# A change to a kernel

A Trainium2 kernel in raw Bass. Each change is traced through the code before it is run; then its result is given, and at the end why.

## The kernel

This version passes the check below.

~~~python
from contextlib import ExitStack
import concourse.bass as bass
from concourse import mybir
F32 = mybir.dt.float32
F32R = mybir.dt.float32r
U32 = mybir.dt.uint32
ALU = mybir.AluOpType
ACT = mybir.ActivationFunctionType
AX_X = mybir.AxisListType.X
P = 128
D = 16
BANK = 512
MB = BANK // P
RING = 5
ACT_CREDIT = 3
DVE_CREDIT = 2
FOLD_CREDIT = 2
PREP = 4
def build(nc, dense_ctx, ids, tables, W_top1, b_top1, W_top2, b_top2, W_top3, W1, b1, W2, b2, eye, out):
    B, DC = dense_ctx.shape
    S, M, _ = W1.shape
    NB = B // P
    SHIFTS = (M + 1) // 2
    PAIRS = SHIFTS * M
    CH = 7
    CK = (PAIRS + CH - 1) // CH
    EXT = M + SHIFTS - 1
    NG = (M + MB - 1) // MB
    H1, H2 = W_top1.shape[1], W_top2.shape[1]
    act_banks = [q for q in range(NG) if q % RING % 2 == 0]
    dve_banks = [q for q in range(NG) if q % RING % 2 == 1]
    NA, NV = len(act_banks), len(dve_banks)
    assert (S, NG, NA, NV, D) == (P, 2 * RING, 6, 4, 16)
    def fields(q):
        return range(MB * q, min(MB * q + MB, M))
    with ExitStack() as ctx:
        def sb(name, shape, dt=F32):
            return ctx.enter_context(nc.sbuf_tensor(name, shape, dt))
        def sem(name):
            return ctx.enter_context(nc.semaphore(name))
        y_bank = ctx.enter_context(nc.psum_tensor("y_bank", [P, RING, BANK], F32))
        turn_bank = ctx.enter_context(nc.psum_tensor("turn_bank", [P, 2, BANK], F32))
        x1_bank = ctx.enter_context(nc.psum_tensor("x1_bank", [P, BANK], F32))
        ident = sb("ident", [P, P])
        idx = sb("idx", [P, M], U32)
        emb = sb("emb", [P, M * D])
        x0 = sb("x0", [P, D // 4, 4, EXT])
        pairs = sb("pairs", [P, 2, CH * CK])
        pairs_t = sb("pairs_t", [P, 2, CH, 2 * P])
        w1_ext = sb("w1_ext", [P, EXT, EXT])
        w1_fold = sb("w1_fold", [P, CH * CK])
        w1_t = sb("w1_t", [P, CH, S])
        w2_raw = sb("w2_raw", [P, P, M])
        w2_high = sb("w2_high", [P, M * S], F32R)
        w2_low = sb("w2_low", [P, M * S], F32R)
        b1_col = sb("b1_col", [P, 1])
        b2_row = sb("b2_row", [P, S])
        x1_full = sb("x1_full", [P, D, P])
        x1_high = sb("x1_high", [P, 2, 2 * P], F32R)
        x1_low = sb("x1_low", [P, 2, 2 * P], F32R)
        scaled = sb("scaled", [P, 2, NA, BANK])
        pool_sum = sb("pool_sum", [P, 2, BANK])
        mac = sb("mac", [P, 2, 2 * S])
        fold4 = sb("fold4", [P, BANK])
        fold2 = sb("fold2", [P, 2 * S])
        fold1 = sb("fold1", [P, S])
        p2_part = sb("p2_part", [P, S])
        p1_all = sb("p1_all", [P, B])
        p2_all = sb("p2_all", [P, NB * S])
        p2_t = sb("p2_t", [P, B])
        dense = sb("dense", [P, NB, DC])
        dense_t = sb("dense_t", [P, B])
        wt1 = sb("wt1", [P, 3, H1])
        wt2 = sb("wt2", [P, H1 // P, H2])
        wt3 = sb("wt3", [P, H2 // P])
        bt1 = sb("bt1", [P, H1 // P])
        bt2 = sb("bt2", [P, H2 // P])
        h1 = sb("h1", [P, H1 // P, BANK])
        h2 = sb("h2", [P, H2 // P, BANK])
        y_row = sb("y_row", [1, B])
        ids_in = sem("ids_in")
        ident_in = sem("ident_in")
        w1_in = sem("w1_in")
        w2_in = sem("w2_in")
        small_in = sem("small_in")
        gathered = sem("gathered")
        w1_step = sem("w1_step")
        w1_turned = sem("w1_turned")
        w1_copied = sem("w1_copied")
        w2_turned = sem("w2_turned")
        w2_rounded = sem("w2_rounded")
        w2_split = sem("w2_split")
        dense_turned = sem("dense_turned")
        dense_copied = sem("dense_copied")
        staged = sem("staged")
        paired = sem("paired")
        turned = sem("turned")
        evacuated = sem("evacuated")
        l1_done = sem("l1_done")
        x1_rounded = sem("x1_rounded")
        x1_split = sem("x1_split")
        y_for_act = sem("y_for_act")
        y_for_dve = sem("y_for_dve")
        act_scaled = sem("act_scaled")
        mac_done = sem("mac_done")
        dve_read = sem("dve_read")
        pool_added = sem("pool_added")
        fold_step = sem("fold_step")
        folded = sem("folded")
        p1_reduced = sem("p1_reduced")
        p2_turned = sem("p2_turned")
        p2_copied = sem("p2_copied")
        top_sum = sem("top_sum")
        top_act = sem("top_act")
        y_out = sem("y_out")
        block = ctx.enter_context(nc.Block())
        @block.sync
        def _(sp):
            sp.dma_start(idx[:, :], ids[0:P, :]).then_inc(ids_in, 16)
            sp.dma_start(w1_ext[:, 0:M, 0:M], W1).then_inc(w1_in, 16)
            sp.dma_start(ident[:, :], eye).then_inc(ident_in, 16)
            sp.dma_start(w2_raw[:, :, :], W2).then_inc(w2_in, 16)
            small = [
                (b1_col[:, :], b1.rearrange("(s o) -> s o", o=1)),
                (b2_row[:, :], b2.rearrange("(o s) -> o s", o=1).to_broadcast([P, S])),
                (dense[:, :, :], dense_ctx.rearrange("(t p) c -> p t c", p=P)),
                (wt1[:, 0:2, :], W_top1[0:2 * P, :].rearrange("(c p) n -> p c n", p=P)),
                (wt1[0:DC, 2, :], W_top1[2 * P:2 * P + DC, :]),
                (wt2[:, :, :], W_top2.rearrange("(c p) n -> p c n", p=P)),
                (wt3[:, :], W_top3.rearrange("(c p) o -> p (c o)", p=P)),
                (bt1[:, :], b_top1.rearrange("(c p) -> p c", p=P)),
                (bt2[:, :], b_top2.rearrange("(c p) -> p c", p=P)),
            ]
            with nc.allow_non_contiguous_dma(reason="a few hundred bias and W_top3 elements"):
                for dst, src in small:
                    sp.dma_start(dst, src).then_inc(small_in, 16)
            with sp.Fori(0, NB - 1, 1) as i:
                sp.wait_ge(gathered, i * (16 * M) + 16 * M)
                sp.dma_start(idx[:, :], ids[bass.ds(i * P + P, P), :]).then_inc(ids_in, 16)
            sp.wait_ge(top_act, 2 * (H1 // P + H2 // P + 1))
            sp.dma_start(out.rearrange("b o -> o b"), y_row[:, :]).then_inc(y_out, 16)
            sp.wait_ge(y_out, 16)
        SMALL = 16 * 9
        @block.gpsimd
        def _(pool):
            def gather(f):
                pool.indirect_dma_start(emb[:, f * D:(f + 1) * D], None, tables[f],
                                        bass.IndirectOffsetOnAxis(ap=idx[:, f:f + 1], axis=0)).then_inc(gathered, 16)
            def products(i, t):
                i, t = (i + 1, t - D) if t >= D else (i, t)
                g, dd = t // 4, t % 4
                pool.wait_ge(staged, i * 8 + (2 * g + 2))
                if not (isinstance(i, int) and i == 0 and t < 2):
                    pool.wait_ge(turned, i * (2 * D) + (2 * t - 2))
                base = x0[:, g, dd, 0:M]
                near = base.unsqueeze(1).to_broadcast([P, SHIFTS, M])
                far = bass.AP(base.tensor, base.offset, [list(base.ap[0]), [1, SHIFTS], [1, M]])
                dst = pairs[:, t % 2, 0:PAIRS].rearrange("p (k h) -> p k h", h=M)
                pool.tensor_tensor(dst, near, far, ALU.mult).then_inc(paired, 1)
            def add_first(i, t):
                pool.wait_ge(act_scaled, i * (NA * D) + (NA * t + 2 + ACT_CREDIT))
                pool.wait_ge(folded, i * D + (t - 1 + FOLD_CREDIT))
                pool.tensor_tensor(pool_sum[:, t % 2, :], scaled[:, t % 2, 0, :], scaled[:, t % 2, 1, :],
                                   ALU.add).then_inc(pool_added, 1)
            FIRST, LAST = 1, 9
            share = [M * n // (LAST - FIRST + 1) for n in range(LAST - FIRST + 2)]
            def body(i, last=False):
                for t in range(D):
                    if not last and t == FIRST:
                        pool.wait_ge(staged, i * 8 + 8)
                        pool.wait_ge(ids_in, i * 16 + 32)
                    if not (last and t + PREP >= D):
                        products(i, t + PREP)
                    if not last and FIRST <= t <= LAST:
                        for f in range(share[t - FIRST], share[t - FIRST + 1]):
                            gather(f)
                    add_first(i, t)
            pool.wait_ge(ids_in, 16)
            for f in range(M):
                gather(f)
            pool.wait_ge(w1_step, 1)
            for t in range(PREP):
                products(0, t)
            with pool.Fori(0, NB - 1, 1) as i:
                body(i)
            body(NB - 1, last=True)
        @block.tensor
        def _(pe):
            def turn(i, t, half):
                i, t = (i + 1, t - D) if t >= D else (i, t)
                if half == 0:
                    pe.wait_ge(paired, i * D + (t + 1))
                if not (isinstance(i, int) and i == 0 and t == 0):
                    pe.wait_ge(evacuated, i * (2 * D) + (2 * t - 1 + half))
                chunks = range(0, 4) if half == 0 else range(4, CH)
                for n, c in enumerate(chunks):
                    mm = pe.transpose(turn_bank[0:CK, half, n * P:(n + 1) * P],
                                      pairs[:, t % 2, c * CK:(c + 1) * CK], ident[:, :])
                mm.then_inc(turned, 1)
            def layer1(i, pair, c):
                i, pair = (i + 1, pair - D // 2) if pair >= D // 2 else (i, pair)
                if c == 0:
                    pe.wait_ge(evacuated, i * (2 * D) + (4 * pair + 4))
                    if not (isinstance(i, int) and i == 0 and pair == 0):
                        pe.wait_ge(x1_rounded, i * (D // 2) + pair)
                mm = pe.matmul(x1_bank[:, 0:2 * P], w1_t[0:CK, c, :], pairs_t[0:CK, pair % 2, c, :],
                               start=(c == 0), stop=(c == CH - 1))
                if c == CH - 1:
                    mm.then_inc(l1_done, 1)
            def layer2(i, t, q):
                bank, n = q % RING, S * len(fields(q))
                if q == 0 and t % 2 == 0:
                    pe.wait_ge(x1_split, i * (D // 2) + (t // 2 + 1))
                if q in act_banks:
                    pe.wait_ge(act_scaled, i * (NA * D) + (NA * t + act_banks.index(q) + 1))
                else:
                    pe.wait_ge(dve_read, i * (NV * D) + (NV * t + dve_banks.index(q) + 1))
                cols = slice(MB * S * q, MB * S * q + n)
                high = x1_high[:, t // 2 % 2, t % 2 * P:(t % 2 + 1) * P]
                low = x1_low[:, t // 2 % 2, t % 2 * P:(t % 2 + 1) * P]
                dst = y_bank[:, bank, 0:n]
                pe.matmul(dst, low, w2_high[:, cols], start=True, stop=False)
                pe.matmul(dst, high, w2_low[:, cols], start=False, stop=False)
                mm = pe.matmul(dst, high, w2_high[:, cols], start=False, stop=True)
                mm.then_inc(y_for_act if q in act_banks else y_for_dve, 1)
            BEHIND = [
                {0: ("l1", 0), 1: ("turn", 0), 2: ("l1", 1), 4: ("l1", 2), 5: ("turn", 1), 7: ("l1", 3)},
                {0: ("l1", 4), 1: ("l1", 5), 2: ("l1", 6), 5: ("turn", 0), 7: ("turn", 1)},
            ]
            def body(i, last=False):
                for t in range(D):
                    for q in range(NG):
                        layer2(i, t, q)
                        what, n = BEHIND[t % 2].get(q, (None, 0))
                        if what == "l1" and not (last and t // 2 + 1 >= D // 2):
                            layer1(i, t // 2 + 1, n)
                        if what == "turn" and not (last and t + PREP >= D):
                            turn(i, t + PREP, n)
            pe.wait_ge(ident_in, 16)
            pe.wait_ge(w2_in, 16)
            for q in range(NG):
                if q >= RING:
                    pe.wait_ge(w2_split, q - RING + 1)
                for n, m in enumerate(fields(q)):
                    mm = pe.transpose(y_bank[:, q % RING, n * P:(n + 1) * P], w2_raw[:, :, m], ident[:, :])
                mm.then_inc(w2_turned, 1)
            pe.wait_ge(w1_step, 6)
            for c in range(CH):
                mm = pe.transpose(turn_bank[0:CK, c // 4, c % 4 * P:(c % 4 + 1) * P],
                                  w1_fold[:, c * CK:(c + 1) * CK], ident[:, :])
            mm.then_inc(w1_turned, 1)
            pe.wait_ge(small_in, SMALL)
            for half in range(2):
                if half:
                    pe.wait_ge(dense_copied, 1)
                for n in range(NB // 2):
                    mm = pe.transpose(x1_bank[0:DC, n * P:(n + 1) * P], dense[:, half * NB // 2 + n, :], ident[:, :])
                mm.then_inc(dense_turned, 1)
            pe.wait_ge(w1_copied, 1)
            for t in range(PREP):
                turn(0, t, 0)
                turn(0, t, 1)
            pe.wait_ge(dense_copied, 2)
            for c in range(CH):
                layer1(0, 0, c)
            pe.wait_ge(w2_split, NG)
            with pe.Fori(0, NB - 1, 1) as i:
                body(i)
            body(NB - 1, last=True)
            pe.wait_ge(folded, NB * D + FOLD_CREDIT)
            for half in range(2):
                for n in range(NB // 2):
                    b = half * NB // 2 + n
                    mm = pe.transpose(turn_bank[:, half, n * P:(n + 1) * P], p2_all[:, b * S:(b + 1) * S], ident[:, :])
                mm.then_inc(p2_turned, 1)
            pe.wait_ge(p1_reduced, NB)
            pe.wait_ge(act_scaled, NB * NA * D + ACT_CREDIT)
            step = 0
            for half in range(2):
                rows = slice(half * BANK, (half + 1) * BANK)
                pe.wait_ge(p2_copied, half + 1)
                for c in range(H1 // P):
                    if step >= RING:
                        pe.wait_ge(top_act, step - RING + 1)
                    dst = y_bank[:, step % RING, :]
                    cols = slice(c * P, (c + 1) * P)
                    pe.matmul(dst, wt1[:, 0, cols], p1_all[:, rows], start=True, stop=False)
                    pe.matmul(dst, wt1[0:DC, 2, cols], dense_t[0:DC, rows], start=False, stop=False)
                    pe.matmul(dst, wt1[:, 1, cols], p2_t[:, rows], start=False, stop=True).then_inc(top_sum, 1)
                    step += 1
                pe.wait_ge(top_act, step)
                for c in range(H2 // P):
                    for k in range(H1 // P):
                        mm = pe.matmul(y_bank[:, step % RING, :], wt2[:, k, c * P:(c + 1) * P], h1[:, k, :],
                                       start=(k == 0), stop=(k == H1 // P - 1))
                    mm.then_inc(top_sum, 1)
                    step += 1
                pe.wait_ge(top_act, step)
                for k in range(H2 // P):
                    mm = pe.matmul(y_bank[0:1, step % RING, :], wt3[:, k:k + 1], h2[:, k, :],
                                   start=(k == 0), stop=(k == H2 // P - 1))
                mm.then_inc(top_sum, 1)
                step += 1
        @block.scalar
        def _(act):
            def scale(i, t, a):
                q = act_banks[a]
                if a == 0:
                    act.wait_ge(folded, i * D + (t - 1 + FOLD_CREDIT))
                act.wait_ge(y_for_act, i * (NA * D) + (NA * t + a + 1))
                for n, m in enumerate(fields(q)):
                    ins = act.activation(scaled[:, t % 2, a, n * S:(n + 1) * S], y_bank[:, q % RING, n * S:(n + 1) * S],
                                         ACT.Copy, scale=x0[:, t // 4, t % 4, m:m + 1])
                ins.then_inc(act_scaled, 1)
            def evacuate(i, t, half):
                i, t = (i + 1, t - D) if t >= D else (i, t)
                act.wait_ge(turned, i * (2 * D) + (2 * t + half + 1))
                if t % 2 == 0 and half == 0 and not (isinstance(i, int) and i == 0 and t < 4):
                    act.wait_ge(l1_done, i * (D // 2) + (t // 2 - 1))
                c0, c1 = (0, 4) if half == 0 else (4, CH)
                act.activation(pairs_t[0:CK, t // 2 % 2, c0:c1, t % 2 * P:(t % 2 + 1) * P],
                               turn_bank[0:CK, half, 0:(c1 - c0) * P].rearrange("p (c n) -> p c n", n=P),
                               ACT.Copy).then_inc(evacuated, 1)
            def first_maps(i, pair):
                i, pair = (i + 1, pair - D // 2) if pair >= D // 2 else (i, pair)
                act.wait_ge(l1_done, i * (D // 2) + (pair + 1))
                if pair == 0 and not (isinstance(i, int) and i == 0):
                    act.wait_ge(p1_reduced, i)
                act.activation(x1_full[:, 2 * pair:2 * pair + 2, :],
                               x1_bank[:, 0:2 * P].rearrange("p (d n) -> p d n", n=P),
                               ACT.Relu, bias=b1_col[:, 0:1])
                act.activation(x1_high[:, pair % 2, :], x1_bank[:, 0:2 * P],
                               ACT.Relu, bias=b1_col[:, 0:1]).then_inc(x1_rounded, 1)
            BEHIND = [
                {1: ("evacuate", 0), 3: ("evacuate", 1)},
                {1: ("maps", 0), 3: ("evacuate", 0), 4: ("evacuate", 1)},
            ]
            def body(i, last=False):
                for t in range(D):
                    for a in range(NA):
                        scale(i, t, a)
                        what, n = BEHIND[t % 2].get(a, (None, 0))
                        if what == "maps" and not (last and t // 2 + 1 >= D // 2):
                            first_maps(i, t // 2 + 1)
                        if what == "evacuate" and not (last and t + PREP >= D):
                            evacuate(i, t + PREP, n)
            act.sem_inc(act_scaled, ACT_CREDIT)
            for q in range(NG):
                act.wait_ge(w2_turned, q + 1)
                n = S * len(fields(q))
                act.activation(w2_high[:, MB * S * q:MB * S * q + n], y_bank[:, q % RING, 0:n],
                               ACT.Copy).then_inc(w2_rounded, 1)
            act.wait_ge(w1_turned, 1)
            act.activation(w1_t[0:CK, 0:4, :], turn_bank[0:CK, 0, :].rearrange("p (c n) -> p c n", n=P), ACT.Copy)
            act.activation(w1_t[0:CK, 4:CH, :], turn_bank[0:CK, 1, 0:(CH - 4) * P].rearrange("p (c n) -> p c n", n=P),
                           ACT.Copy).then_inc(w1_copied, 1)
            act.wait_ge(small_in, SMALL)
            for half in range(2):
                act.wait_ge(dense_turned, half + 1)
                act.activation(dense_t[0:DC, half * BANK:(half + 1) * BANK], x1_bank[0:DC, :],
                               ACT.Copy).then_inc(dense_copied, 1)
            for t in range(PREP):
                evacuate(0, t, 0)
                evacuate(0, t, 1)
            first_maps(0, 0)
            with act.Fori(0, NB - 1, 1) as i:
                body(i)
            body(NB - 1, last=True)
            for half in range(2):
                act.wait_ge(p2_turned, half + 1)
                act.activation(p2_t[:, half * BANK:(half + 1) * BANK], turn_bank[:, half, :],
                               ACT.Copy).then_inc(p2_copied, 1)
            step = 0
            for half in range(2):
                for c in range(H1 // P):
                    act.wait_ge(top_sum, step + 1)
                    act.activation(h1[:, c, :], y_bank[:, step % RING, :], ACT.Relu,
                                   bias=bt1[:, c:c + 1]).then_inc(top_act, 1)
                    step += 1
                for c in range(H2 // P):
                    act.wait_ge(top_sum, step + 1)
                    act.activation(h2[:, c, :], y_bank[:, step % RING, :], ACT.Relu,
                                   bias=bt2[:, c:c + 1]).then_inc(top_act, 1)
                    step += 1
                act.wait_ge(top_sum, step + 1)
                act.activation(y_row[:, half * BANK:(half + 1) * BANK], y_bank[0:1, step % RING, :],
                               ACT.Copy).then_inc(top_act, 1)
                step += 1
        @block.vector
        def _(dve):
            def macs(i, t, v, part):
                i, t = (i + 1, t - D) if t >= D else (i, t)
                q = dve_banks[v]
                if part == 0:
                    dve.wait_ge(y_for_dve, i * (NV * D) + (NV * t + v + 1))
                for n in (2 * part, 2 * part + 1):
                    m = MB * q + n
                    src = y_bank[:, q % RING, n * S:(n + 1) * S]
                    dst = mac[:, t % 2, n % 2 * S:(n % 2 + 1) * S]
                    x = x0[:, t // 4, t % 4, m:m + 1]
                    if v == 0 and n == 1:
                        ins = dve.tensor_scalar(dst, src, x, None, ALU.mult)
                    else:
                        if n == 1:
                            dve.wait_ge(dve_read, i * (NV * D) + (NV * t + v + DVE_CREDIT))
                        elif v or n:
                            dve.wait_ge(mac_done, i * (3 * NV * D) + (3 * NV * t + 3 * v + max(n - 1, 0)))
                        first = b2_row[:, :] if v == 0 and n == 0 else dst
                        ins = dve.scalar_tensor_tensor(out=dst, in0=src, scalar=x, in1=first,
                                                       op0=ALU.mult, op1=ALU.add)
                    if n < 3:
                        ins.then_inc(mac_done, 1)
                    else:
                        ins.then_inc(dve_read, 1)
            def fold(i, t, step):
                mine = scaled[:, t % 2]
                done = NA * t + ACT_CREDIT
                if step:
                    dve.wait_ge(fold_step, i * (7 * D) + (7 * t + step))
                if step == 0:
                    dve.wait_ge(act_scaled, i * (NA * D) + (done + 4))
                    dve.tensor_tensor(fold4[:, :], mine[:, 2, :], mine[:, 3, :], ALU.add).then_inc(fold_step, 1)
                elif step == 1:
                    dve.wait_ge(act_scaled, i * (NA * D) + (done + 5))
                    dve.tensor_tensor(fold4[:, :], fold4[:, :], mine[:, 4, :], ALU.add).then_inc(fold_step, 1)
                elif step == 2:
                    n = S * len(fields(NG - 1))
                    dve.wait_ge(act_scaled, i * (NA * D) + (done + 6))
                    dve.tensor_tensor(fold4[:, 0:n], fold4[:, 0:n], mine[:, 5, 0:n], ALU.add).then_inc(fold_step, 1)
                elif step == 3:
                    dve.wait_ge(pool_added, i * D + (t + 1))
                    dve.tensor_tensor(fold4[:, :], fold4[:, :], pool_sum[:, t % 2, :], ALU.add).then_inc(fold_step, 1)
                elif step == 4:
                    dve.tensor_tensor(fold2[:, :], fold4[:, 0:2 * S], fold4[:, 2 * S:4 * S], ALU.add).then_inc(fold_step, 1)
                elif step == 5:
                    dve.wait_ge(dve_read, i * (NV * D) + (NV * t + NV + DVE_CREDIT))
                    dve.tensor_tensor(fold2[:, :], fold2[:, :], mac[:, t % 2, :], ALU.add).then_inc(fold_step, 1)
                elif step == 6:
                    dve.tensor_tensor(fold1[:, :], fold2[:, 0:S], fold2[:, S:2 * S], ALU.add).then_inc(fold_step, 1)
                elif t == 0:
                    dve.tensor_scalar(p2_part[:, :], fold1[:, :], 0.0, None, ALU.max).then_inc(folded, 1)
                else:
                    dve.wait_ge(folded, i * D + (t + FOLD_CREDIT))
                    dst = p2_part[:, :] if t < D - 1 else p2_all[:, bass.ds(i * S, S)]
                    dve.scalar_tensor_tensor(out=dst, in0=fold1[:, :], scalar=0.0, in1=p2_part[:, :],
                                             op0=ALU.max, op1=ALU.add).then_inc(folded, 1)
            def stage(g):
                src = emb[:, :].rearrange("p (m d) -> p d m", d=D)[:, 4 * g:4 * g + 4, :]
                dve.tensor_copy(x0[:, g, :, 0:M], src).then_inc(staged, 1)
                dve.tensor_copy(x0[:, g, :, M:EXT], src[:, :, 0:EXT - M]).then_inc(staged, 1)
            def low_part(i, pair):
                i, pair = (i + 1, pair - D // 2) if pair >= D // 2 else (i, pair)
                dve.wait_ge(x1_rounded, i * (D // 2) + (pair + 1))
                full = x1_full[:, 2 * pair:2 * pair + 2, :].rearrange("p d n -> p (d n)")
                dve.tensor_tensor(x1_low[:, pair % 2, :], full, x1_high[:, pair % 2, :].bitcast(F32),
                                  ALU.subtract).then_inc(x1_split, 1)
            def body(i, last=False):
                stage(3)
                for t in range(D):
                    for step in range(8):
                        if not (last and t == D - 1):
                            macs(i, t + 1, step // 2, step % 2)
                        fold(i, t, step)
                        if step == 5 and t % 2 == 0 and not (last and t == D - 2):
                            low_part(i, t // 2 + 1)
                    if not last and 10 <= t <= 12:
                        if t == 10:
                            dve.wait_ge(gathered, i * (16 * M) + 32 * M)
                        stage(t - 10)
                    if t == D - 3:
                        dve.tensor_reduce(p1_all[:, bass.ds(i * P, P)], x1_full[:, :, :].rearrange("p d n -> p n d"),
                                          AX_X, ALU.add).then_inc(p1_reduced, 1)
            dve.sem_inc(dve_read, DVE_CREDIT)
            dve.sem_inc(folded, FOLD_CREDIT)
            dve.memset(pairs[:, :, PAIRS:CH * CK], 0.0).then_inc(w1_step, 1)
            dve.memset(w1_fold[:, PAIRS:CH * CK], 0.0).then_inc(w1_step, 1)
            dve.wait_ge(w1_in, 16)
            W = EXT - M
            dve.tensor_copy(w1_ext[:, 0:M, M:EXT], w1_ext[:, 0:M, 0:W]).then_inc(w1_step, 1)
            dve.tensor_copy(w1_ext[:, M:EXT, 0:M], w1_ext[:, 0:W, 0:M]).then_inc(w1_step, 1)
            flat = w1_ext[:, 0, 0:M]
            part = list(flat.ap[0])
            over = bass.AP(flat.tensor, flat.offset + 1, [part, [1, SHIFTS - 1], [EXT + 1, M]])
            under = bass.AP(flat.tensor, flat.offset + EXT, [part, [EXT, SHIFTS - 1], [EXT + 1, M]])
            diag = bass.AP(flat.tensor, flat.offset, [part, [EXT + 1, M]])
            dve.tensor_copy(w1_fold[:, 0:M], diag).then_inc(w1_step, 1)
            dve.wait_ge(w1_step, 4)
            dve.tensor_tensor(w1_fold[:, M:PAIRS].rearrange("p (k h) -> p k h", h=M), over, under,
                              ALU.add).then_inc(w1_step, 1)
            dve.wait_ge(small_in, SMALL)
            for q in range(NG):
                dve.wait_ge(w2_rounded, q + 1)
                n = S * len(fields(q))
                cols = slice(MB * S * q, MB * S * q + n)
                dve.tensor_tensor(w2_low[:, cols], y_bank[:, q % RING, 0:n], w2_high[:, cols].bitcast(F32),
                                  ALU.subtract).then_inc(w2_split, 1)
            dve.wait_ge(gathered, 16 * M)
            for g in range(3):
                stage(g)
            low_part(0, 0)
            for step in range(8):
                macs(0, 0, step // 2, step % 2)
            with dve.Fori(0, NB - 1, 1) as i:
                body(i)
            body(NB - 1, last=True)
_TABLES = [f"tbl_{n}" for n in range(39)]
_INS = (["dense_ctx", "ids"] + _TABLES + ["W_top1", "b_top1", "W_top2", "b_top2", "W_top3",
        "L0_rec_W1", "L0_rec_b1", "L0_rec_W2", "L0_rec_b2"])
def kernel(**inputs):
    import numpy as _np
    import concourse.bacc as _bacc
    from concourse import mybir as _mybir
    from concourse.bass_utils import run_bass_kernel_spmd as _run
    nc = _bacc.Bacc("TRN2", target_bir_lowering=False, num_devices=1)
    arrays, aps = {}, {}
    for name in _INS + ["identity"]:
        a = _np.eye(128, dtype=_np.float32) if name == "identity" else _np.ascontiguousarray(inputs[name])
        arrays[f"in_{name}"] = a
        aps[name] = nc.dram_tensor(f"in_{name}", a.shape, _mybir.dt.from_np(a.dtype), kind="ExternalInput").ap()
    rows = inputs["ids"].shape[0]
    out = nc.dram_tensor("out_y", (rows, 1), _mybir.dt.float32, kind="ExternalOutput").ap()
    ids = aps["ids"].bitcast(_mybir.dt.uint32)
    build(nc, aps["dense_ctx"], ids, [aps[n] for n in _TABLES], aps["W_top1"], aps["b_top1"], aps["W_top2"],
          aps["b_top2"], aps["W_top3"], aps["L0_rec_W1"], aps["L0_rec_b1"], aps["L0_rec_W2"], aps["L0_rec_b2"],
          aps["identity"], out)
    r = _run(nc, [arrays], core_ids=[0])
    return r.results[0]["out_y"]
~~~

## The check

Each version is built for the chip and then run in the instruction-level simulator with its race detector on. The run must end, and the outputs must be finite and agree with the reference within bounds. A version can fail by a data race, a semaphore race, a deadlock, NaN or inf, wrong values, a read of memory that it has not written, or a refusal by the build. The simulator fills memory that was never written with NaN and refuses most reads of bytes that still belong to an earlier tile.

## Change 1, to the kernel above

~~~diff
--- before.py
+++ after.py
@@ -12,8 +12,9 @@
 BANK = 512
 MB = BANK // P
 RING = 5
-ACT_CREDIT = 3
-DVE_CREDIT = 2
+DVE_BANKS = (2, 5, 8)
+ACT_CREDIT = 4
+DVE_CREDIT = 3
 FOLD_CREDIT = 2
 PREP = 4
 def build(nc, dense_ctx, ids, tables, W_top1, b_top1, W_top2, b_top2, W_top3, W1, b1, W2, b2, eye, out):
@@ -27,10 +28,17 @@
     EXT = M + SHIFTS - 1
     NG = (M + MB - 1) // MB
     H1, H2 = W_top1.shape[1], W_top2.shape[1]
-    act_banks = [q for q in range(NG) if q % RING % 2 == 0]
-    dve_banks = [q for q in range(NG) if q % RING % 2 == 1]
+    dve_banks = list(DVE_BANKS)
+    act_banks = [q for q in range(NG) if q not in dve_banks]
     NA, NV = len(act_banks), len(dve_banks)
-    assert (S, NG, NA, NV, D) == (P, 2 * RING, 6, 4, 16)
+    assert (S, NG, NA, NV, D) == (P, 2 * RING, 7, 3, 16)
+    GATHER = range(1, 11)
+    def pool_banks(t):
+        return 3 if t in GATHER else 4
+    def pool_steps(t):
+        return sum(pool_banks(n) - 1 for n in range(t))
+    def fold_steps(t):
+        return sum(NA - pool_banks(n) + 3 for n in range(t))
     def fields(q):
         return range(MB * q, min(MB * q + MB, M))
     with ExitStack() as ctx:
@@ -46,11 +54,14 @@
         emb = sb("emb", [P, M * D])
         x0 = sb("x0", [P, D // 4, 4, EXT])
         pairs = sb("pairs", [P, 2, CH * CK])
-        pairs_t = sb("pairs_t", [P, 2, CH, 2 * P])
+        pairs_high = sb("pairs_high", [P, 2, CH, 2 * P], F32R)
+        pairs_low = sb("pairs_low", [P, 2, CH, 2 * P], F32R)
         w1_ext = sb("w1_ext", [P, EXT, EXT])
         w1_fold = sb("w1_fold", [P, CH * CK])
-        w1_t = sb("w1_t", [P, CH, S])
-        w2_raw = sb("w2_raw", [P, P, M])
+        w1_high = sb("w1_high", [P, CH, S], F32R)
+        w1_low = sb("w1_low", [P, CH, S], F32R)
+        w2_flat = sb("w2_flat", [P, P * M])
+        w2_raw = w2_flat[:, :].rearrange("p (h m) -> p h m", m=M)
         w2_high = sb("w2_high", [P, M * S], F32R)
         w2_low = sb("w2_low", [P, M * S], F32R)
         b1_col = sb("b1_col", [P, 1])
@@ -75,8 +86,8 @@
         wt3 = sb("wt3", [P, H2 // P])
         bt1 = sb("bt1", [P, H1 // P])
         bt2 = sb("bt2", [P, H2 // P])
-        h1 = sb("h1", [P, H1 // P, BANK])
-        h2 = sb("h2", [P, H2 // P, BANK])
+        h1 = w2_flat[:, 0:H1 // P * BANK].rearrange("p (c n) -> p c n", n=BANK)
+        h2 = w2_flat[:, H1 // P * BANK:(H1 + H2) // P * BANK].rearrange("p (c n) -> p c n", n=BANK)
         y_row = sb("y_row", [1, B])
         ids_in = sem("ids_in")
         ident_in = sem("ident_in")
@@ -86,7 +97,8 @@
         gathered = sem("gathered")
         w1_step = sem("w1_step")
         w1_turned = sem("w1_turned")
-        w1_copied = sem("w1_copied")
+        w1_rounded = sem("w1_rounded")
+        w1_split = sem("w1_split")
         w2_turned = sem("w2_turned")
         w2_rounded = sem("w2_rounded")
         w2_split = sem("w2_split")
@@ -95,7 +107,8 @@
         staged = sem("staged")
         paired = sem("paired")
         turned = sem("turned")
-        evacuated = sem("evacuated")
+        pairs_rounded = sem("pairs_rounded")
+        pairs_split = sem("pairs_split")
         l1_done = sem("l1_done")
         x1_rounded = sem("x1_rounded")
         x1_split = sem("x1_split")
@@ -157,24 +170,28 @@
                 far = bass.AP(base.tensor, base.offset, [list(base.ap[0]), [1, SHIFTS], [1, M]])
                 dst = pairs[:, t % 2, 0:PAIRS].rearrange("p (k h) -> p k h", h=M)
                 pool.tensor_tensor(dst, near, far, ALU.mult).then_inc(paired, 1)
-            def add_first(i, t):
+            def add_banks(i, t):
+                mine = scaled[:, t % 2]
+                dst = pool_sum[:, t % 2, :]
+                pool.wait_ge(folded, i * D + (t - 1 + FOLD_CREDIT))
                 pool.wait_ge(act_scaled, i * (NA * D) + (NA * t + 2 + ACT_CREDIT))
-                pool.wait_ge(folded, i * D + (t - 1 + FOLD_CREDIT))
-                pool.tensor_tensor(pool_sum[:, t % 2, :], scaled[:, t % 2, 0, :], scaled[:, t % 2, 1, :],
-                                   ALU.add).then_inc(pool_added, 1)
-            FIRST, LAST = 1, 9
-            share = [M * n // (LAST - FIRST + 1) for n in range(LAST - FIRST + 2)]
+                pool.tensor_tensor(dst, mine[:, 0, :], mine[:, 1, :], ALU.add).then_inc(pool_added, 1)
+                for n in range(2, pool_banks(t)):
+                    pool.wait_ge(act_scaled, i * (NA * D) + (NA * t + n + 1 + ACT_CREDIT))
+                    pool.wait_ge(pool_added, i * pool_steps(D) + (pool_steps(t) + n - 1))
+                    pool.tensor_tensor(dst, dst, mine[:, n, :], ALU.add).then_inc(pool_added, 1)
+            share = [M * n // len(GATHER) for n in range(len(GATHER) + 1)]
             def body(i, last=False):
                 for t in range(D):
-                    if not last and t == FIRST:
+                    if not last and t == GATHER[0]:
                         pool.wait_ge(staged, i * 8 + 8)
                         pool.wait_ge(ids_in, i * 16 + 32)
                     if not (last and t + PREP >= D):
                         products(i, t + PREP)
-                    if not last and FIRST <= t <= LAST:
-                        for f in range(share[t - FIRST], share[t - FIRST + 1]):
+                    if not last and t in GATHER:
+                        for f in range(share[t - GATHER[0]], share[t - GATHER[0] + 1]):
                             gather(f)
-                    add_first(i, t)
+                    add_banks(i, t)
             pool.wait_ge(ids_in, 16)
             for f in range(M):
                 gather(f)
@@ -191,7 +208,7 @@
                 if half == 0:
                     pe.wait_ge(paired, i * D + (t + 1))
                 if not (isinstance(i, int) and i == 0 and t == 0):
-                    pe.wait_ge(evacuated, i * (2 * D) + (2 * t - 1 + half))
+                    pe.wait_ge(pairs_split, i * (2 * D) + (2 * t - 1 + half))
                 chunks = range(0, 4) if half == 0 else range(4, CH)
                 for n, c in enumerate(chunks):
                     mm = pe.transpose(turn_bank[0:CK, half, n * P:(n + 1) * P],
@@ -200,21 +217,25 @@
             def layer1(i, pair, c):
                 i, pair = (i + 1, pair - D // 2) if pair >= D // 2 else (i, pair)
                 if c == 0:
-                    pe.wait_ge(evacuated, i * (2 * D) + (4 * pair + 4))
+                    pe.wait_ge(pairs_split, i * (2 * D) + (4 * pair + 4))
                     if not (isinstance(i, int) and i == 0 and pair == 0):
                         pe.wait_ge(x1_rounded, i * (D // 2) + pair)
-                mm = pe.matmul(x1_bank[:, 0:2 * P], w1_t[0:CK, c, :], pairs_t[0:CK, pair % 2, c, :],
-                               start=(c == 0), stop=(c == CH - 1))
+                dst = x1_bank[:, 0:2 * P]
+                high, low = pairs_high[0:CK, pair % 2, c, :], pairs_low[0:CK, pair % 2, c, :]
+                pe.matmul(dst, w1_low[0:CK, c, :], high, start=(c == 0), stop=False)
+                pe.matmul(dst, w1_high[0:CK, c, :], low, start=False, stop=False)
+                mm = pe.matmul(dst, w1_high[0:CK, c, :], high, start=False, stop=(c == CH - 1))
                 if c == CH - 1:
                     mm.then_inc(l1_done, 1)
             def layer2(i, t, q):
                 bank, n = q % RING, S * len(fields(q))
                 if q == 0 and t % 2 == 0:
                     pe.wait_ge(x1_split, i * (D // 2) + (t // 2 + 1))
-                if q in act_banks:
-                    pe.wait_ge(act_scaled, i * (NA * D) + (NA * t + act_banks.index(q) + 1))
+                before, n_t = (q - RING, t) if q >= RING else (q + RING, t - 1)
+                if before in act_banks:
+                    pe.wait_ge(act_scaled, i * (NA * D) + (NA * n_t + act_banks.index(before) + 1 + ACT_CREDIT))
                 else:
-                    pe.wait_ge(dve_read, i * (NV * D) + (NV * t + dve_banks.index(q) + 1))
+                    pe.wait_ge(dve_read, i * (NV * D) + (NV * n_t + dve_banks.index(before) + 1 + DVE_CREDIT))
                 cols = slice(MB * S * q, MB * S * q + n)
                 high = x1_high[:, t // 2 % 2, t % 2 * P:(t % 2 + 1) * P]
                 low = x1_low[:, t // 2 % 2, t % 2 * P:(t % 2 + 1) * P]
@@ -224,8 +245,8 @@
                 mm = pe.matmul(dst, high, w2_high[:, cols], start=False, stop=True)
                 mm.then_inc(y_for_act if q in act_banks else y_for_dve, 1)
             BEHIND = [
-                {0: ("l1", 0), 1: ("turn", 0), 2: ("l1", 1), 4: ("l1", 2), 5: ("turn", 1), 7: ("l1", 3)},
-                {0: ("l1", 4), 1: ("l1", 5), 2: ("l1", 6), 5: ("turn", 0), 7: ("turn", 1)},
+                {0: ("l1", 0), 2: ("l1", 1), 4: ("turn", 0), 6: ("turn", 1), 7: ("l1", 2), 8: ("l1", 3)},
+                {0: ("l1", 4), 1: ("l1", 5), 2: ("l1", 6), 4: ("turn", 0), 6: ("turn", 1)},
             ]
             def body(i, last=False):
                 for t in range(D):
@@ -256,7 +277,7 @@
                 for n in range(NB // 2):
                     mm = pe.transpose(x1_bank[0:DC, n * P:(n + 1) * P], dense[:, half * NB // 2 + n, :], ident[:, :])
                 mm.then_inc(dense_turned, 1)
-            pe.wait_ge(w1_copied, 1)
+            pe.wait_ge(w1_split, 2)
             for t in range(PREP):
                 turn(0, t, 0)
                 turn(0, t, 1)
@@ -273,7 +294,7 @@
                     b = half * NB // 2 + n
                     mm = pe.transpose(turn_bank[:, half, n * P:(n + 1) * P], p2_all[:, b * S:(b + 1) * S], ident[:, :])
                 mm.then_inc(p2_turned, 1)
-            pe.wait_ge(p1_reduced, NB)
+            pe.wait_ge(p1_reduced, 4 * NB)
             pe.wait_ge(act_scaled, NB * NA * D + ACT_CREDIT)
             step = 0
             for half in range(2):
@@ -312,28 +333,28 @@
                     ins = act.activation(scaled[:, t % 2, a, n * S:(n + 1) * S], y_bank[:, q % RING, n * S:(n + 1) * S],
                                          ACT.Copy, scale=x0[:, t // 4, t % 4, m:m + 1])
                 ins.then_inc(act_scaled, 1)
-            def evacuate(i, t, half):
+            def pairs_to_high(i, t, half):
                 i, t = (i + 1, t - D) if t >= D else (i, t)
                 act.wait_ge(turned, i * (2 * D) + (2 * t + half + 1))
                 if t % 2 == 0 and half == 0 and not (isinstance(i, int) and i == 0 and t < 4):
                     act.wait_ge(l1_done, i * (D // 2) + (t // 2 - 1))
                 c0, c1 = (0, 4) if half == 0 else (4, CH)
-                act.activation(pairs_t[0:CK, t // 2 % 2, c0:c1, t % 2 * P:(t % 2 + 1) * P],
+                act.activation(pairs_high[0:CK, t // 2 % 2, c0:c1, t % 2 * P:(t % 2 + 1) * P],
                                turn_bank[0:CK, half, 0:(c1 - c0) * P].rearrange("p (c n) -> p c n", n=P),
-                               ACT.Copy).then_inc(evacuated, 1)
+                               ACT.Copy).then_inc(pairs_rounded, 1)
             def first_maps(i, pair):
                 i, pair = (i + 1, pair - D // 2) if pair >= D // 2 else (i, pair)
                 act.wait_ge(l1_done, i * (D // 2) + (pair + 1))
                 if pair == 0 and not (isinstance(i, int) and i == 0):
-                    act.wait_ge(p1_reduced, i)
+                    act.wait_ge(p1_reduced, i * 4)
                 act.activation(x1_full[:, 2 * pair:2 * pair + 2, :],
                                x1_bank[:, 0:2 * P].rearrange("p (d n) -> p d n", n=P),
                                ACT.Relu, bias=b1_col[:, 0:1])
                 act.activation(x1_high[:, pair % 2, :], x1_bank[:, 0:2 * P],
                                ACT.Relu, bias=b1_col[:, 0:1]).then_inc(x1_rounded, 1)
             BEHIND = [
-                {1: ("evacuate", 0), 3: ("evacuate", 1)},
-                {1: ("maps", 0), 3: ("evacuate", 0), 4: ("evacuate", 1)},
+                {3: ("high", 0), 4: ("high", 1)},
+                {2: ("maps", 0), 3: ("high", 0), 4: ("high", 1)},
             ]
             def body(i, last=False):
                 for t in range(D):
@@ -342,8 +363,8 @@
                         what, n = BEHIND[t % 2].get(a, (None, 0))
                         if what == "maps" and not (last and t // 2 + 1 >= D // 2):
                             first_maps(i, t // 2 + 1)
-                        if what == "evacuate" and not (last and t + PREP >= D):
-                            evacuate(i, t + PREP, n)
+                        if what == "high" and not (last and t + PREP >= D):
+                            pairs_to_high(i, t + PREP, n)
             act.sem_inc(act_scaled, ACT_CREDIT)
             for q in range(NG):
                 act.wait_ge(w2_turned, q + 1)
@@ -351,17 +372,17 @@
                 act.activation(w2_high[:, MB * S * q:MB * S * q + n], y_bank[:, q % RING, 0:n],
                                ACT.Copy).then_inc(w2_rounded, 1)
             act.wait_ge(w1_turned, 1)
-            act.activation(w1_t[0:CK, 0:4, :], turn_bank[0:CK, 0, :].rearrange("p (c n) -> p c n", n=P), ACT.Copy)
-            act.activation(w1_t[0:CK, 4:CH, :], turn_bank[0:CK, 1, 0:(CH - 4) * P].rearrange("p (c n) -> p c n", n=P),
-                           ACT.Copy).then_inc(w1_copied, 1)
+            for half, (c0, c1) in enumerate([(0, 4), (4, CH)]):
+                src = turn_bank[0:CK, half, 0:(c1 - c0) * P].rearrange("p (c n) -> p c n", n=P)
+                act.activation(w1_high[0:CK, c0:c1, :], src, ACT.Copy).then_inc(w1_rounded, 1)
             act.wait_ge(small_in, SMALL)
             for half in range(2):
                 act.wait_ge(dense_turned, half + 1)
                 act.activation(dense_t[0:DC, half * BANK:(half + 1) * BANK], x1_bank[0:DC, :],
                                ACT.Copy).then_inc(dense_copied, 1)
             for t in range(PREP):
-                evacuate(0, t, 0)
-                evacuate(0, t, 1)
+                pairs_to_high(0, t, 0)
+                pairs_to_high(0, t, 1)
             first_maps(0, 0)
             with act.Fori(0, NB - 1, 1) as i:
                 body(i)
@@ -414,28 +435,31 @@
                         ins.then_inc(dve_read, 1)
             def fold(i, t, step):
                 mine = scaled[:, t % 2]
-                done = NA * t + ACT_CREDIT
+                first = pool_banks(t)
+                banks = NA - first
+                if step > banks + 3:
+                    return
                 if step:
-                    dve.wait_ge(fold_step, i * (7 * D) + (7 * t + step))
+                    dve.wait_ge(fold_step, i * fold_steps(D) + (fold_steps(t) + step))
                 if step == 0:
-                    dve.wait_ge(act_scaled, i * (NA * D) + (done + 4))
-                    dve.tensor_tensor(fold4[:, :], mine[:, 2, :], mine[:, 3, :], ALU.add).then_inc(fold_step, 1)
-                elif step == 1:
-                    dve.wait_ge(act_scaled, i * (NA * D) + (done + 5))
-                    dve.tensor_tensor(fold4[:, :], fold4[:, :], mine[:, 4, :], ALU.add).then_inc(fold_step, 1)
-                elif step == 2:
-                    n = S * len(fields(NG - 1))
-                    dve.wait_ge(act_scaled, i * (NA * D) + (done + 6))
-                    dve.tensor_tensor(fold4[:, 0:n], fold4[:, 0:n], mine[:, 5, 0:n], ALU.add).then_inc(fold_step, 1)
-                elif step == 3:
-                    dve.wait_ge(pool_added, i * D + (t + 1))
+                    dve.wait_ge(act_scaled, i * (NA * D) + (NA * t + first + 2 + ACT_CREDIT))
+                    dve.tensor_tensor(fold4[:, :], mine[:, first, :], mine[:, first + 1, :],
+                                      ALU.add).then_inc(fold_step, 1)
+                elif step < banks - 1:
+                    a = first + 1 + step
+                    n = S * len(fields(act_banks[a]))
+                    dve.wait_ge(act_scaled, i * (NA * D) + (NA * t + a + 1 + ACT_CREDIT))
+                    dve.tensor_tensor(fold4[:, 0:n], fold4[:, 0:n], mine[:, a, 0:n], ALU.add).then_inc(fold_step, 1)
+                elif step == banks - 1:
+                    dve.wait_ge(pool_added, i * pool_steps(D) + pool_steps(t + 1))
                     dve.tensor_tensor(fold4[:, :], fold4[:, :], pool_sum[:, t % 2, :], ALU.add).then_inc(fold_step, 1)
-                elif step == 4:
-                    dve.tensor_tensor(fold2[:, :], fold4[:, 0:2 * S], fold4[:, 2 * S:4 * S], ALU.add).then_inc(fold_step, 1)
-                elif step == 5:
+                elif step == banks:
+                    dve.tensor_tensor(fold2[:, :], fold4[:, 0:2 * S], fold4[:, 2 * S:4 * S],
+                                      ALU.add).then_inc(fold_step, 1)
+                elif step == banks + 1:
                     dve.wait_ge(dve_read, i * (NV * D) + (NV * t + NV + DVE_CREDIT))
                     dve.tensor_tensor(fold2[:, :], fold2[:, :], mac[:, t % 2, :], ALU.add).then_inc(fold_step, 1)
-                elif step == 6:
+                elif step == banks + 2:
                     dve.tensor_tensor(fold1[:, :], fold2[:, 0:S], fold2[:, S:2 * S], ALU.add).then_inc(fold_step, 1)
                 elif t == 0:
                     dve.tensor_scalar(p2_part[:, :], fold1[:, :], 0.0, None, ALU.max).then_inc(folded, 1)
@@ -444,6 +468,19 @@
                     dst = p2_part[:, :] if t < D - 1 else p2_all[:, bass.ds(i * S, S)]
                     dve.scalar_tensor_tensor(out=dst, in0=fold1[:, :], scalar=0.0, in1=p2_part[:, :],
                                              op0=ALU.max, op1=ALU.add).then_inc(folded, 1)
+            def pairs_to_low(i, t, half):
+                i, t = (i + 1, t - D) if t >= D else (i, t)
+                dve.wait_ge(pairs_rounded, i * (2 * D) + (2 * t + half + 1))
+                c0, c1 = (0, 4) if half == 0 else (4, CH)
+                at = (slice(0, CK), t // 2 % 2, slice(c0, c1), slice(t % 2 * P, (t % 2 + 1) * P))
+                src = turn_bank[0:CK, half, 0:(c1 - c0) * P].rearrange("p (c n) -> p c n", n=P)
+                dve.tensor_tensor(pairs_low[at], src, pairs_high[at].bitcast(F32), ALU.subtract).then_inc(pairs_split, 1)
+            def sum_p1(i, part):
+                n = P // 4
+                ins = dve.tensor_reduce(p1_all[:, bass.ds(i * P + part * n, n)],
+                                        x1_full[:, :, part * n:(part + 1) * n].rearrange("p d n -> p n d"),
+                                        AX_X, ALU.add)
+                ins.then_inc(p1_reduced, 1)
             def stage(g):
                 src = emb[:, :].rearrange("p (m d) -> p d m", d=D)[:, 4 * g:4 * g + 4, :]
                 dve.tensor_copy(x0[:, g, :, 0:M], src).then_inc(staged, 1)
@@ -454,22 +491,28 @@
                 full = x1_full[:, 2 * pair:2 * pair + 2, :].rearrange("p d n -> p (d n)")
                 dve.tensor_tensor(x1_low[:, pair % 2, :], full, x1_high[:, pair % 2, :].bitcast(F32),
                                   ALU.subtract).then_inc(x1_split, 1)
+            ORDER = [("mac", 0, 0), ("fold", 0), ("mac", 0, 1), ("fold", 1), ("mac", 1, 0), ("fold", 2), ("x1",),
+                     ("mac", 1, 1), ("fold", 3), ("low", 0), ("p1", 0), ("mac", 2, 0), ("fold", 4), ("mac", 2, 1),
+                     ("fold", 5), ("low", 1), ("fold", 6), ("p1", 1), ("fold", 7)]
+            P1 = {(D - 4, 1): 0, (D - 3, 0): 1, (D - 3, 1): 2, (D - 2, 0): 3}
             def body(i, last=False):
                 stage(3)
                 for t in range(D):
-                    for step in range(8):
-                        if not (last and t == D - 1):
-                            macs(i, t + 1, step // 2, step % 2)
-                        fold(i, t, step)
-                        if step == 5 and t % 2 == 0 and not (last and t == D - 2):
+                    for what, *n in ORDER:
+                        if what == "mac" and not (last and t == D - 1):
+                            macs(i, t + 1, *n)
+                        if what == "fold":
+                            fold(i, t, *n)
+                        if what == "low" and not (last and t + 1 + PREP >= D):
+                            pairs_to_low(i, t + 1 + PREP, *n)
+                        if what == "x1" and t % 2 == 0 and not (last and t == D - 2):
                             low_part(i, t // 2 + 1)
+                        if what == "p1" and (t, *n) in P1:
+                            sum_p1(i, P1[(t, *n)])
                     if not last and 10 <= t <= 12:
                         if t == 10:
                             dve.wait_ge(gathered, i * (16 * M) + 32 * M)
                         stage(t - 10)
-                    if t == D - 3:
-                        dve.tensor_reduce(p1_all[:, bass.ds(i * P, P)], x1_full[:, :, :].rearrange("p d n -> p n d"),
-                                          AX_X, ALU.add).then_inc(p1_reduced, 1)
             dve.sem_inc(dve_read, DVE_CREDIT)
             dve.sem_inc(folded, FOLD_CREDIT)
             dve.memset(pairs[:, :, PAIRS:CH * CK], 0.0).then_inc(w1_step, 1)
@@ -494,12 +537,23 @@
                 cols = slice(MB * S * q, MB * S * q + n)
                 dve.tensor_tensor(w2_low[:, cols], y_bank[:, q % RING, 0:n], w2_high[:, cols].bitcast(F32),
                                   ALU.subtract).then_inc(w2_split, 1)
+            for half, (c0, c1) in enumerate([(0, 4), (4, CH)]):
+                dve.wait_ge(w1_rounded, half + 1)
+                src = turn_bank[0:CK, half, 0:(c1 - c0) * P].rearrange("p (c n) -> p c n", n=P)
+                dve.tensor_tensor(w1_low[0:CK, c0:c1, :], src, w1_high[0:CK, c0:c1, :].bitcast(F32),
+                                  ALU.subtract).then_inc(w1_split, 1)
             dve.wait_ge(gathered, 16 * M)
             for g in range(3):
                 stage(g)
+            for t in range(PREP):
+                pairs_to_low(0, t, 0)
+                pairs_to_low(0, t, 1)
             low_part(0, 0)
-            for step in range(8):
-                macs(0, 0, step // 2, step % 2)
+            for v in range(NV):
+                macs(0, 0, v, 0)
+                macs(0, 0, v, 1)
+                if v:
+                    pairs_to_low(0, PREP, v - 1)
             with dve.Fori(0, NB - 1, 1) as i:
                 body(i)
             body(NB - 1, last=True)
~~~

### Trace

**Step 1. The diff, hunk by hunk.**
- Constants: `DVE_BANKS = (2, 5, 8)`, `ACT_CREDIT` 4, `DVE_CREDIT` 3. NA becomes 7, NV becomes 3. Helpers `pool_banks`, `pool_steps` and `fold_steps` are new.
- SBUF: `pairs_t` becomes `pairs_high` and `pairs_low`, `w1_t` becomes `w1_high` and `w1_low` (F32R), and `h1`/`h2` become views of `w2_flat`.
- Semaphores: `w1_rounded`, `w1_split`, `pairs_rounded` and `pairs_split` replace `w1_copied` and `evacuated`.
- Pool: `add_banks` adds 3 or 4 banks, and gathers run over t = 1..10.
- PE: three matmuls per layer 1 chunk, new ring waits, new `BEHIND`, and `p1_reduced` wait of `4 * NB`.
- ACT: `pairs_to_high`, the `p1_reduced` wait `i * 4`, new `BEHIND`.
- DVE: parametrised `fold`, `pairs_to_low`, `sum_p1` in quarters, an `ORDER` list, a `P1` map, and new setup work.

**Step 2. Sizes.** With 39 tables M is 39, so SHIFTS = 20, PAIRS = 780, CK = 112, EXT = 58 and NG = 10. `act_banks` is [0,1,3,4,6,7,9], so the assertion (7, 3) holds. `scaled` grows by 4096 B, `pairs_low` adds 14336 and `w1_low` adds 3584, while `h1` and `h2` leave. H1, H2 and DC are not printed, so no exact total can be formed. The views need (H1+H2)*4 ≤ 4992 elements. PSUM stays at 5+2+1 = 8 banks.

**Step 3. Do `h1`/`h2` overwrite live W2 bytes?** PE reads `w2_raw` in the setup transposes, and ACT waits for `w2_turned` up to NG before its later work. Its first `h1` write follows `top_sum`. The alias is ordered.

**Step 4. Ring waits in `layer2`.** At i=0, t=0: q=0 looks at bank 5 (DVE index 1), -3+1+1+3 = 2. q=1 gives -7+4+1+4 = 2, q=2 gives 3, q=3 gives -3+2+1+3 = 3, and q=4 gives -7+6+1+4 = 4. All lie within the credits 4 and 3. q=5 looks at bank 0: `act_scaled` ≥ 0+0+1+4 = 5, exactly after the first scale. The formula counts the prior user of each ring slot, and the setup users are closed by `pe.wait_ge(w2_split, NG)`.

**Step 5. Fold counts.** For t=0, first = 4 and banks = 3: step 0 adds 4 and 5, step 1 adds 6, step 2 adds the Pool sum, steps 3 to 5 make `fold2`, `fold2` plus mac, and `fold1`, step 6 signals `folded`, and step 7 returns. That is 6 increments, matching `NA - pool_banks(n) + 3`. For t=5, first = 3 gives 7. Pool increments are 3 and 2, matching `pool_steps`. Only a=6 (q=9) is 384 wide, and it is never a full-width operand. The in-place Pool add waits for its own `pool_added`.

**Step 6. Are the pair buffers protected?** `turn(t, half)` waits `pairs_split` ≥ 2t-1+half, so the low part of t-1 has read that turn bank. DVE reads it only after `pairs_rounded`, so ACT is finished there. `pairs_high` is rewritten after `l1_done` ≥ t//2-1, and DVE inherits that through `pairs_rounded`. `layer1` waits 4*pair+4, all four halves. The high and low operands are both F32R, and in the subtraction only one input is in PSUM. No race is visible.

**Step 7. First trip, cross-engine order.** Setup does low parts of t=0..3, then v=1 and v=2 each do a half of t=4. `pairs_to_low(0,4,0)` needs ACT after a=3, which needs `turned` ≥ 9, posted by PE after q=4. This proceeds. In the DVE body at t=0, `("x1",)` needs `first_maps(0,1)`, run by ACT at t=1 after a=2, with `l1_done` ≥ 2 posted by PE at t=1 after q=2. For that pair there is no `p1_reduced` wait, so it proceeds too. `("low", 0)` next needs ACT at t=1 after a=3, which is reachable.

**Step 8. Are the `p1` quarters safe against early reads?** `P1` is {(12,1):0, (13,0):1, (13,1):2, (14,0):3}. At t=12 the item `("x1",)` calls `low_part(0, 7)`, waiting `x1_rounded` ≥ 8, before `("p1", 1)`. All eight pairs of `x1_full` exist by then, so the reads are ordered.

**Step 9. Are the quarters early enough for the rewrite?** In trip i=0, DVE at t=14 reaches `("x1",)`, which stands right after `("fold", 2)`. The condition `t % 2 == 0 and not (last and t == D - 2)` holds, so `low_part(0, 8)` runs. It remaps to (1, 0) and issues `dve.wait_ge(x1_rounded, 9)`.

`x1_rounded` has reached 8, from pairs 0..7. The ninth increment is `first_maps(1, 0)`, which ACT runs at t=15 after a=2, since t//2+1 = 8. Its pair is 0 and its `i` is a loop expression, so it first executes `act.wait_ge(p1_reduced, i * 4)`, that is ≥ 4.

DVE has issued quarter 0 at t=12 and quarters 1 and 2 at t=13, so `p1_reduced` is at most 3. Quarter 3 is `(D - 2, 0)`, run at `("p1", 0)` in t=14. In `ORDER`, `("p1", 0)` comes after `("x1",)`, `("mac", 1, 1)`, `("fold", 3)` and `("low", 0)`. DVE cannot reach it while its own wait stands.

Thus DVE waits for ACT's ninth `x1_rounded`, and ACT waits for DVE's fourth `p1_reduced`. No other engine increments either semaphore. The Trainium skill's hang page names an unsatisfiable set of semaphore waits as a kernel-level cause of a hang. Before the change, the single reduction stood at the end of t = D-3, ahead of this wait.

**Step 10. Remaining places.** Gather shares 39*n//10 end at 39, and DVE's wait after t=10 is reachable because Pool issues the last share before its t=10 add. The mac waits of 3*NV keep their pattern. The final `4 * NB` count would match eight trips of four quarters, but is never reached.

**Step 11. Weighing.** The ring, fold, Pool and pair counts close. The space total stays open, since H1, H2 and DC are unprinted, but nothing printed shows a refusal. The cycle in step 9 is independent of schedule and is met in the first loop trip, before any output. The forecast is a deadlock between DVE at t=14, waiting for `x1_rounded` 9, and ACT at t=15, waiting for `p1_reduced` 4.

Verdict before the run: it deadlocks (chance of passing: 3 in 100).

### Result

The version deadlocked.

~~~text
DeadlockException: Deadlock detected!
simulate(): machine quiescent with 14 timeline(s) still parked — deadlock:
  Core 0: ACT waits for DVE, DVE waits for ACT.
  The program has branches, so an instruction said to be still to come may never run.
  Core 0: ACT is stuck at I-4469 (Activation, kernel.py:350): p1_reduced (Sem131) is 3 and must be >= 4. DVE I-6610 (TensorReduce, kernel.py:480) adds 1 on each pass of its loop, and DVE is stuck in that loop at I-6769; 7 more instructions would add to it.
  Core 0: DVE is stuck at I-6769 (TensorTensor, kernel.py:492): x1_rounded (Sem121) is 8 and must be >= 9. ACT I-3591 (Activation, kernel.py:353) adds 1 on each pass of its loop, and ACT is stuck in that loop at I-4469; 14 more instructions would add to it.
  Core 0: PE is stuck at I-2439 (Matmult, kernel.py:2
~~~

## Trying a fix

Step 9 found this fault: ACT's `p1_reduced` at 3, needing 4, and DVE's `x1_rounded` at 8, needing 9, are its two waits. The `P1` line set it off. All four quarters must precede `("x1",)` at t = 14, and pair 7 permits them from t = 12.

~~~diff
--- before.py
+++ after.py
@@ -495,5 +495,5 @@
                      ("mac", 1, 1), ("fold", 3), ("low", 0), ("p1", 0), ("mac", 2, 0), ("fold", 4), ("mac", 2, 1),
                      ("fold", 5), ("low", 1), ("fold", 6), ("p1", 1), ("fold", 7)]
-            P1 = {(D - 4, 1): 0, (D - 3, 0): 1, (D - 3, 1): 2, (D - 2, 0): 3}
+            P1 = {(D - 4, 0): 0, (D - 4, 1): 1, (D - 3, 0): 2, (D - 3, 1): 3}
             def body(i, last=False):
                 stage(3)
~~~

At t = 12 `("x1",)` waits for `x1_rounded` 8 before `("p1", 0)`, so quarter 0 reads finished maps. Quarter 3 ends at t = 13, so ACT's wait for 4 passes and the ninth `x1_rounded` follows. Counts per trip and space stay unchanged. The risk is a second fault in the trip crossing, the last trip or the top layers, none of which the failed run reached; their printed waits close on a recount. Chance of passing: 88 in 100.

The patched version passed the check.

The run confirms that the moved quarters clear both waits and that the whole program ends with agreeing outputs; a chip run was not made. The patch cures the fault and gives up no part of the change: each quarter moves one slot earlier. Moving `("p1", 0)` ahead of `("x1",)` in `ORDER`, with the old `P1`, is another place to mend, not proven by a run.

## Why change 1 failed

The rule that decides the case comes from the code: an engine's stream cannot pass its own wait to reach the increment that the other engine needs. A chip would hang too, since the two waits are unsatisfiable in any schedule.

The trace in hindsight. Step 9 decided it. The space total left open in step 2 is settled as far as the build goes: the failing version was built and simulated, and the patched version passed. That run also settles the final count of `4 * NB` in step 10, since eight trips of four quarters reach it. No second fault showed.

To carry over. When a reduction is split into pieces that a producer waits for before rewriting the buffer, check that the last piece is issued before the consumer engine's own wait on that producer's next round, down to the order of items within one step.
